# A change to a kernel

A Trainium2 kernel in Tile for eight cores. Each change is traced through the code before it is run; then its result is given, and at the end why.

## The inputs

From the reference program:

~~~python
kernel_name = 'mk_adaln_d1_jaxref_r8_046fdc'
~~~

The reference program's inputs, by name, type and shape, before any split over the cores:

~~~text
L0_attn_hidden_states: bfloat16 [2, 512, 512]
L0_attn_w_qa: bfloat16 [512, 192]
L0_attn_g_qa: bfloat16 [192]
L0_attn_w_qb: bfloat16 [192, 6144]
L0_attn_w_kva: bfloat16 [512, 128]
L0_attn_g_kva: bfloat16 [64]
L0_attn_w_kvb: bfloat16 [64, 8192]
L0_attn_w_o: bfloat16 [4096, 512]
L0_ffn_lora_A: bfloat16 [8, 16, 512]
L0_ffn_lora_B: bfloat16 [8, 512, 16]
L0_ffn_W: bfloat16 [512, 512]
L0_ffn_bias: bfloat16 [512]
L0_ffn_lora_weights: bfloat16 [8]
L0_c: bfloat16 [2, 512]
L0_wmod: bfloat16 [512, 3072]
~~~

## The kernel

This version passes the check below.

~~~python
import numpy as np
import ml_dtypes
import concourse.bass as bass
import concourse.tile as tile
from concourse import mybir
from concourse.libnrt import (
    TRN2_NUM_CORES_PER_NODE,
    PhysicalAddress,
    get_dma_mask_from_physical,
    logical_to_physical_core_id,
)
BF = mybir.dt.bfloat16
F32 = mybir.dt.float32
AF = mybir.ActivationFunctionType
ALU = mybir.AluOpType
NODE = TRN2_NUM_CORES_PER_NODE
QK = 192
LN_EPS = 1e-5
RMS_EPS = 1e-6
def input_shard_spec():
    heads = ("core_b", "hbm")
    return {
        "L0_attn_hidden_states": ("core_a", heads, None),
        "L0_attn_w_qb": (None, heads),
        "L0_attn_w_kvb": (None, heads),
        "L0_attn_w_o": (heads, None),
        "L0_c": ("core_a", None),
        "L0_ffn_W": (None, heads),
        "L0_ffn_lora_A": (None, None, heads),
    }
def _rope_tables():
    inv = 1.0 / 10000.0 ** (np.arange(0, 64, 2, dtype=np.float32) / 64.0)
    freqs = np.outer(np.arange(512, dtype=np.float32), inv).astype(np.float32)
    emb = np.concatenate([freqs, freqs], -1)
    cos = np.cos(emb)
    sin = np.sin(emb)
    sin[:, :32] *= -1.0
    return cos, sin
def _q_tables():
    cos, sin = _rope_tables()
    c2 = np.concatenate([cos.T, cos.T], 0)
    s2 = np.concatenate([sin.T, sin.T], 0)
    t = np.concatenate([c2, s2], 1)
    return np.concatenate([t.reshape(128, 2, 512)] * 2, 2).reshape(128, 2048).astype(ml_dtypes.bfloat16)
def _k_tables():
    cos, sin = _rope_tables()
    return np.concatenate([cos, sin], 1).astype(np.float32)
def _bits(mask):
    return [e for e in range(16) if mask >> e & 1]
def _legal(src, dst, engines):
    m = sum(1 << e for e in engines)
    assert get_dma_mask_from_physical(src, dst) & m == m
    return m
def _half_masks(src, dsts):
    far = [[0, 1, 2, 3, 4, 5], [8, 9, 10, 11, 6, 7]] if src & 1 == 0 else [[4, 5, 6, 7, 0, 1], [12, 13, 14, 15, 2, 3]]
    near = range(12, 16) if src & 1 == 0 else range(8, 12)
    return [_legal(src, d, near if d // 2 == src // 2 else far[d & 1]) for d in dsts]
def _all_masks(src, dsts):
    return [_legal(src, d, range(4 * ((d & 1) + 2 * (d // 2 == src // 2)), 4 * ((d & 1) + 2 * (d // 2 == src // 2)) + 4))
            for d in dsts]
def _chip(arm):
    base = arm.logical - arm.logical % 8
    phys = [logical_to_physical_core_id(lg % NODE, arm.node_id_4 & 1, trn_type="TRN2")
            for lg in range(base, base + 8)]
    return arm.logical % 8, phys
def _send(arm, phys, to, mask, src, dst, sem):
    return bass.RemoteDMATransfer(
        dma_engine_mask=mask, srcs=[src],
        dsts=[bass.Dst(dst, rid=arm.pa.rid, pnc=PhysicalAddress.from_phys(phys[to]).pnc, write_sem=sem)],
        alu_op=bass.HOSTGEN_ALU_COPY)
def kernel(tc, ins, outs):
    from contextlib import ExitStack
    with ExitStack() as st:
        _kernel(st, tc, ins, outs)
def _kernel(st, tc, ins, outs):
    nc = tc.nc
    ET = mybir.EngineType
    x_d = ins["L0_attn_hidden_states"]
    c_d = ins["L0_c"]
    wmod_d = ins["L0_wmod"]
    wqa_d = ins["L0_attn_w_qa"]
    wkva_d = ins["L0_attn_w_kva"]
    gqa_d = ins["L0_attn_g_qa"]
    gkva_d = ins["L0_attn_g_kva"]
    wqb_d = ins["L0_attn_w_qb"]
    wkvb_d = ins["L0_attn_w_kvb"]
    wo_d = ins["L0_attn_w_o"]
    la_d = ins["L0_ffn_lora_A"]
    lb_d = ins["L0_ffn_lora_B"]
    fw_d = ins["L0_ffn_W"]
    fb_d = ins["L0_ffn_bias"]
    lw_d = ins["L0_ffn_lora_weights"]
    out_d = outs[0]
    qt_const = nc.inline_tensor(_q_tables(), name="qtab")
    kt_const = nc.inline_tensor(_k_tables(), name="ktab")
    sb = st.enter_context(tc.sbuf_pool(name="sb", bufs=1))
    psS = st.enter_context(tc.psum_pool(name="psS", bufs=3))
    psA = st.enter_context(tc.psum_pool(name="psA", bufs=2))
    psO = st.enter_context(tc.psum_pool(name="psO", bufs=3))
    def T(shape, dt, name):
        return sb.tile(shape, dt, name=name)
    def PS(dt=F32):
        return psS.tile([128, 512 if dt == F32 else 1024], dt, name="ps_s", tag="s")
    def PA(dt=F32):
        return psA.tile([128, 512 if dt == F32 else 1024], dt, name="ps_a", tag="a")
    def PO(dt=F32):
        return psO.tile([128, 512 if dt == F32 else 1024], dt, name="ps_o", tag="o")
    x = T([128, 512], BF, "x")
    cT = T([128, 4], BF, "cT")
    wmC = T([128, 4, 512], BF, "wmC")
    wmS = T([128, 4, 512], BF, "wmS")
    wmM = T([128, 4, 512], BF, "wmM")
    wqa = T([128, 4, 192], BF, "wqa")
    wkva = T([128, 4, 128], BF, "wkva")
    wqb = T([96, 2, 8, 192], BF, "wqb")
    wkvb = T([128, 4, 256], BF, "wkvb")
    wo = T([128, 8, 512], BF, "wo")
    qtab = T([128, 2, 512], BF, "qtab")
    ktab = T([128, 128], F32, "ktab")
    gq_b = T([128, 192], BF, "gq_b")
    gk_b = T([128, 64], BF, "gk_b")
    lA = T([128, 128], BF, "lA")
    lB = [T([128, 8, 16], BF, "lB%d" % i) for i in range(4)]
    fW = T([128, 4, 128], BF, "fW")
    coef = T([128, 1], BF, "coef")
    fb = T([1, 512], BF, "fb")
    sndq = T([96, 256], BF, "sndq")
    sndk = T([128, 328], BF, "sndk")
    qv = T([96, 3, 256], BF, "qv")
    kv = T([128, 3, 328], BF, "kv")
    recv = [T([128, 3, 128], BF, "recv%d" % i) for i in range(4)]
    fin = [[T([128, 2, 256], BF, "fin%d%d" % (g, i)) for i in range(2)] for g in range(4)]
    part = [T([128, 4, 128], BF, "part%d" % i) for i in range(4)]
    res = [T([128, 256], BF, "res%d" % i) for i in range(2)]
    mods = T([128, 4, 4], F32, "mods")
    W2 = T([128, 4, 512], BF, "W2")
    crow = T([128, 512], BF, "crow")
    nc.vector.memset(crow[:], 0.0)
    cc = st.enter_context(tc.collective(
        replica_groups=[list(range(8))],
        shared_outs=[qv[:], kv[:], *[t[:] for t in recv], *[t[:] for f in fin for t in f], mods[:], W2[:], crow[:]], sems=16))
    st.enter_context(tc.manual_schedule(engines={ET.PE, ET.Activation, ET.DVE, ET.Pool, ET.SP}))
    def to_half(items, sems):
        for arm in tc.SwitchCoreId([ET.Pool], n=4 * NODE):
            rank, phys = _chip(arm)
            b0 = rank - rank % 4
            others = [b0 + (rank + j) % 4 for j in range(1, 4)]
            masks = _half_masks(phys[rank], [phys[o] for o in others])
            for (src, dst), sem in zip(items, sems):
                cc.remote_dma_fused([_send(arm, phys, o, m, src(j), dst(3 - j), sem.sem)
                                     for j, o, m in zip(range(1, 4), others, masks)])
    def to_all(items, sems):
        for arm in tc.SwitchCoreId([ET.Pool], n=4 * NODE):
            rank, phys = _chip(arm)
            b0 = rank - rank % 4
            masks = _all_masks(phys[rank], phys[b0:b0 + 4])
            for (src, dst), sem in zip(items, sems):
                cc.remote_dma_fused([_send(arm, phys, b0 + j, masks[j], src, dst(rank), sem.sem) for j in range(4)])
    def own(k, a, c):
        return sndk[:, a:c] if k == 0 else kv[:, k - 1, a:c]
    wm_v = wmod_d[:, :].rearrange("(p j) f -> p j f", p=128)
    nc.scalar.dma_start(out=cT[:], in_=c_d[0, :].rearrange("(p j) -> p j", p=128))
    nc.scalar.preload_act_table_set("natural_log_exp_and_others")
    nc.sync.dma_start(out=x[:], in_=x_d[0, :, :])
    nc.sync.dma_start(out=wmC[:, 0:2, :], in_=wm_v[:, 0:2, 512:1024])
    nc.sync.dma_start(out=wmC[:, 2:4, :], in_=wm_v[:, 2:4, 512:1024])
    nc.sync.dma_start(out=wmS[:, 0:2, :], in_=wm_v[:, 0:2, 0:512])
    nc.sync.dma_start(out=wmS[:, 2:4, :], in_=wm_v[:, 2:4, 0:512])
    nc.sync.dma_start(out=wqa[:], in_=wqa_d[:, :].rearrange("(p j) f -> p j f", p=128))
    nc.sync.dma_start(out=wkva[:], in_=wkva_d[:, :].rearrange("(p j) f -> p j f", p=128))
    nc.sync.dma_start(out=gq_b[:], in_=gqa_d[:].partition_broadcast(128))
    nc.sync.dma_start(out=fb[:], in_=fb_d[:].unsqueeze(0))
    nc.sync.dma_start(out=gk_b[:], in_=gkva_d[:].partition_broadcast(128))
    ident_t = T([128, 128], BF, "ident")
    ident = ident_t[:]
    ones = T([128, 128], BF, "ones")
    nc.vector.memset(ones[:], 1.0)
    nc.gpsimd.affine_select(out=ident, in_=ones[:], pattern=[[-1, 128]], base=0, channel_multiplier=1,
                            compare_op=ALU.is_equal, fill=0.0)
    pid = nc.gpsimd.partition_id()
    nc.gpsimd.dma_start(out=ktab[:], in_=kt_const[bass.ds((pid % 4) * 128, 128), :])
    eps = T([128, 2], F32, "eps")
    nc.vector.memset(eps[:, 0:1], LN_EPS)
    nc.vector.memset(eps[:, 1:2], 1e-18)
    hp = T([128, 2], F32, "hp")
    nc.vector.memset(hp[:], 0.5)
    sig = T([128, 4], F32, "sig")
    siluT = T([128, 4], BF, "siluT")
    silf = T([128, 4], F32, "silf")
    sil2 = T([128, 4, 2], BF, "sil2")
    def h4(ap):
        return ap.rearrange("p (h q) -> p q h", q=4)
    def modcols(ps, w):
        for j in range(4):
            for kc in range(4):
                nc.tensor.matmul(ps[:, kc:kc + 1], lhsT=w(j, kc), rhs=siluT[:, j:j + 1],
                                 start=(j == 0 and kc == 0), stop=(j == 3 and kc == 3))
    def gatecols(ps, n, w):
        for kc in range(4):
            for j in range(4):
                nc.tensor.matmul(ps[:, n + 2 * kc:n + 2 * kc + 2], lhsT=w(j, kc), rhs=sil2[:, j, :],
                                 start=(j == 0), stop=(j == 3))
    def warm(n, w):
        for _ in range(n):
            nc.tensor.matmul(w[:, 0:128], lhsT=ident, rhs=ones[:], start=True, stop=True)
    mc = PA()
    s6a = T([128, 6], F32, "s6a")
    mv = T([128, 2], F32, "mv1")
    rs = T([128, 1], F32, "rs1")
    xn = T([128, 512], BF, "xn")
    hT = T([128, 4, 128], BF, "hT")
    sa = T([128, 4], F32, "sa")
    ca1 = T([128, 4], F32, "ca1")
    nc.vector.bn_stats(s6a[:], x[:])
    nc.scalar.activation(sig[:], cT[:], AF.Exp, scale=-1.0)
    nc.vector.tensor_scalar(sig[:], sig[:], 1.0, None, ALU.add)
    nc.vector.bn_aggr(mv[:], s6a[:])
    nc.vector.reciprocal(sig[:], sig[:])
    nc.scalar.activation(rs[:], mv[:, 1:2], AF.Ln, bias=eps[:, 0:1])
    nc.scalar.activation(rs[:], rs[:], AF.Exp, scale=-0.5)
    nc.vector.tensor_tensor(siluT[:], cT[:], sig[:], ALU.mult)
    nc.vector.tensor_scalar(xn[:], x[:], mv[:, 0:1], rs[:, 0:1], ALU.subtract, ALU.mult)
    nc.vector.memset(wqb[:, 0, 0, 0:2], 0.0)
    nc.sync.dma_start(out=wqb[:], in_=wqb_d[:, :].rearrange("(k p) (h c) -> p k h c", p=96, h=8))
    for e in range(2):
        nc.sync.dma_start(out=wkvb[64 * e:64 * e + 64, :, :],
                          in_=wkvb_d[:, :].rearrange("l (r e c) -> e l r c", r=4, e=2)[e])
    xT = T([128, 4, 128], BF, "xT")
    xtp = PO(BF)
    for hc in range(4):
        nc.tensor.transpose(xtp[:, hc * 128:(hc + 1) * 128], x[:, hc * 128:(hc + 1) * 128], ident)
    nc.scalar.copy(xT[:], xtp[:, 0:512].rearrange("p (h t) -> p h t", h=4))
    modcols(mc, lambda j, kc: h4(wmC[:, j, :])[:, kc, :])
    nc.vector.tensor_scalar(ca1[:], mc[:, 0:4], 1.0, None, ALU.add)
    xps = [PO(BF), PO(BF)]
    for j in (0, 2, 1, 3):
        nc.tensor.transpose(xps[j // 2][:, (j % 2) * 128:(j % 2 + 1) * 128], h4(xn[:])[:, j, :], ident)
    ms = PA()
    modcols(ms, lambda j, kc: h4(wmS[:, j, :])[:, kc, :])
    nc.vector.tensor_copy(sa[:], ms[:, 0:4])
    for j in range(4):
        src = xps[j // 2][:, (j % 2) * 128:(j % 2 + 1) * 128]
        if j < 2:
            nc.vector.tensor_scalar(hT[:, j, :], src, ca1[:, j:j + 1], sa[:, j:j + 1], ALU.mult, ALU.add)
        else:
            nc.scalar.activation(hT[:, j, :], src, AF.Identity, scale=ca1[:, j:j + 1], bias=sa[:, j:j + 1])
    nc.gpsimd.dma_start(out=coef[:], in_=lw_d[:].unsqueeze(1).to_broadcast([8, 16]))
    pid_v = nc.vector.partition_id()
    sel = T([128, 128], BF, "sel")
    sod = T([128, 128], BF, "sod")
    selo = T([128, 1], F32, "selo")
    selc = T([128, 1], F32, "selc")
    nc.vector.tensor_reduce(selc[:], ident_t[:, 0:8].rearrange("p (a b) -> p a b", b=2)[:, :, 0],
                            mybir.AxisListType.X, ALU.add)
    nc.vector.tensor_copy(sel[:], selc[:].to_broadcast([128, 128]))
    nc.vector.tensor_reduce(selo[:], ident_t[:, 0:8].rearrange("p (a b) -> p a b", b=2)[:, :, 1],
                            mybir.AxisListType.X, ALU.add)
    nc.vector.tensor_copy(sod[:], selo[:].to_broadcast([128, 128]))
    nc.vector.memset(sndk[:], 1.0)
    nc.vector.tensor_tensor(silf[:], cT[:], sig[:], ALU.mult)
    nc.vector.tensor_copy(sil2[:, :, 0], siluT[:])
    nc.vector.tensor_tensor(sil2[:, :, 1], silf[:], siluT[:], ALU.subtract)
    z2 = PA()
    z = PA()
    for j in (0, 2, 1, 3):
        nc.tensor.matmul(z2[:, 0:64], lhsT=hT[:, j, :], rhs=wkva[:, j, 64:128], start=(j == 0), stop=(j == 3))
        nc.tensor.matmul(z[:, 0:192], lhsT=hT[:, j, :], rhs=wqa[:, j, :], start=(j == 0), stop=False)
        nc.tensor.matmul(z[:, 192:256], lhsT=hT[:, j, :], rhs=wkva[:, j, 0:64], start=False, stop=(j == 3))
    wp = PS()
    warm(9, wp)
    zq, zk, zr = z[:, 0:192], z[:, 192:256], z2[:, 0:64]
    ssq = T([128, 2], F32, "ssq")
    junk = T([128, 256], BF, "junk")
    rinv = T([128, 2], F32, "rinv")
    kin = T([128, 192], BF, "kin")
    qc = T([128, 192], BF, "qc")
    kr1 = T([128, 64], F32, "kr1")
    kr2 = T([128, 64], F32, "kr2")
    wqT = T([128, 8, 2, 96], BF, "wqT")
    wkT = T([128, 8, 64], BF, "wkT")
    wvT = T([128, 4, 2, 64], BF, "wvT")
    nc.gpsimd.memset(wvT[0:1, 0, 0, :], 0.0)
    nc.gpsimd.dma_start(out=qtab[:], in_=qt_const[:, :].rearrange("p (a t) -> p a t", a=2)[
        :, :, bass.ds((pid % 4) * 128, 512)])
    WA = T([96, 2, 8, 64], BF, "WA")
    WR = T([96, 2, 8, 64], BF, "WR")
    WB = T([96, 2, 2, 64], BF, "WB")
    nc.scalar.activation(junk[:, 0:192], zq, AF.Square, scale=192.0 ** -0.5, accum_out=ssq[:, 0:1])
    nc.scalar.activation(junk[:, 192:256], zk, AF.Square, scale=64.0 ** -0.5, accum_out=ssq[:, 1:2])
    nc.vector.tensor_tensor(kr1[:], zr, ktab[:, 0:64], ALU.mult)
    nc.vector.tensor_tensor(kr2[:, 0:32], zr[:, 32:64], ktab[:, 64:96], ALU.mult)
    nc.vector.tensor_tensor(kr2[:, 32:64], zr[:, 0:32], ktab[:, 96:128], ALU.mult)
    nc.vector.tensor_tensor(kin[:, 64:128], kr1[:], kr2[:], ALU.add)
    nc.gpsimd.tensor_tensor(rinv[:], ssq[:], hp[:], ALU.pow)
    nc.vector.tensor_scalar(rinv[:], rinv[:], RMS_EPS, None, ALU.add)
    nc.vector.reciprocal(rinv[:], rinv[:])
    nc.vector.scalar_tensor_tensor(qc[:], zq, rinv[:, 0:1], gq_b[:], ALU.mult, ALU.mult)
    nc.vector.scalar_tensor_tensor(
        kin[:].rearrange("p (a c) -> p a c", a=3)[:, 0:3:2, :], zk.unsqueeze(1).to_broadcast([128, 2, 64]),
        rinv[:, 1:2], gk_b[:].unsqueeze(1).to_broadcast([128, 2, 64]), ALU.mult, ALU.mult)
    for k in range(2):
        nc.gpsimd.tensor_copy(WB[:, k, :, 0:32], wqb[:, k, 0:2, 160:192])
        nc.gpsimd.tensor_copy(WB[:, k, :, 32:64], wqb[:, k, 0:2, 128:160])
    def wq_half(half):
        ps = PS(BF)
        pv = ps[:, 0:768].rearrange("p (h k c) -> p h k c", h=4, k=2)
        for h in range(4):
            for k in range(2):
                nc.tensor.transpose(pv[:, h, k, :], wqb[:, k, 4 * half + h, 0:128], ident[0:96, 0:96])
        nc.scalar.copy(wqT[:, 4 * half:4 * half + 4, :, :], pv)
    wq_half(0)
    wq_half(1)
    tq = PO(BF)
    for k in range(2):
        nc.tensor.transpose(tq[0:96, k * 128:(k + 1) * 128], qc[:, k * 96:(k + 1) * 96], ident)
    tk = PO(BF)
    for e in range(2):
        nc.tensor.transpose(tk[:, e * 128:e * 128 + 128], kin[:, 64 - 64 * e:192 - 64 * e], ident)
    ps = PA(BF)
    for r in range(4):
        nc.tensor.transpose(ps[:, r * 128:(r + 1) * 128], wkvb[:, r, 0:128], ident)
    nc.scalar.copy(wkT[:], ps[:, 0:512].rearrange("p (h l) -> p h l", h=8))
    nc.vector.tensor_copy(sndq[:], tq[0:96, 0:256])
    nc.vector.tensor_copy(sndk[:, 0:256], tk[:, 0:256])
    nc.vector.tensor_copy(sndk[:, 256:320], kin[:, 0:64])
    for k in range(2):
        nc.vector.tensor_copy(WR[:, k, :, :], wqb[:, k, :, 128:192])
    to_half([(lambda j: sndq[:], lambda s: qv[:, s, :]), (lambda j: sndk[:], lambda s: kv[:, s, :])],
            [cc.sems[5], cc.sems[0]])
    nc.gpsimd.dma_start(out=wmM[:], in_=wmod_d[:, bass.ds((pid % 4) * 512 + 1024, 512)].rearrange(
        "(p j) f -> p j f", p=128))
    nc.gpsimd.memset(wo[0:1, 0, 0:2], 0.0)
    def load_wo(rs):
        for r in rs:
            nc.sync.dma_start(out=wo[:, 2 * r:2 * r + 2, :],
                              in_=wo_d[256 * r:256 * r + 256, :].rearrange("(h p) f -> p h f", p=128))
    load_wo([0, 1])
    def wv_trans():
        ps = PS(BF)
        for r in range(4):
            nc.tensor.transpose(ps[:, r * 128:(r + 1) * 128], wkvb[:, r, 128:256], ident)
        pv = ps[:, 0:512].rearrange("p (r e l) -> p r e l", r=4, e=2)
        nc.scalar.copy(wvT[:], pv)
    Q = T([128, 8, 512], BF, "Q")
    O = T([128, 4, 8, 64], BF, "O")
    OT = T([128, 4, 512], BF, "OT")
    L = T([128, 8, 4], F32, "L")
    Wvo = T([128, 4, 512], BF, "Wvo")
    ga = T([128, 4], F32, "ga")
    Ps = {}
    def qmm(dst, w, r, part=None):
        for o in range(2):
            if part not in (None, o):
                continue
            for k in range(2):
                rhs = sndq[:, k * 128:(k + 1) * 128] if o == 0 else qv[:, :, k * 128:(k + 1) * 128]
                nc.tensor.matmul(dst[:, 0:128] if o == 0 else dst[:, 128:512],
                                 lhsT=w[:, k, 2 * r:2 * r + 2, :].rearrange("p h c -> p (h c)"), rhs=rhs,
                                 start=(k == 0 and o == (part or 0)), stop=(k == 1 and o == 1))
    def qrope(r, first=None):
        t = sb.tile([128, 2, 512], BF, name="t12", tag="t12", bufs=2)
        c = slice(0, 512)
        if first:
            c = slice(128, 512)
            nc.vector.tensor_tensor(t[:, :, 0:128], first[:, 0:256].rearrange("p (a t) -> p a t", a=2),
                                    qtab[:, :, 0:128], ALU.mult)
            yield
        op = ALU.subtract if r > 0 else ALU.add
        if r > 0:
            rr = PA()
            qmm(rr, WR, r)
            u = sb.tile([128, 512], BF, name="u", tag="u", bufs=2)
            nc.vector.tensor_tensor(u[:], rr[:, :], qtab[:, 1, :], ALU.mult)
            nc.vector.tensor_tensor(t[:, 0, :], rr[:, :], qtab[:, 0, :], ALU.mult)
            for i in range(4):
                nc.sync.dma_start(out=t[32 * i:32 * i + 32, 1, :], in_=u[32 * (i ^ 1):32 * (i ^ 1) + 32, :])
            yield
        else:
            rr, b = PA(), PO()
            qmm(rr, WR, r, 1 if first else None)
            qmm(b, WB, r, 1 if first else None)
            nc.vector.tensor_tensor(t[:, 0, c], rr[:, c], qtab[:, 0, c], ALU.mult)
            nc.vector.tensor_tensor(t[:, 1, c], b[:, c], qtab[:, 1, c], ALU.mult)
        eng = nc.gpsimd if r > 1 else nc.vector
        eng.tensor_tensor(Q[0:64, 2 * r, :], t[0:64, 0, :], t[0:64, 1, :], op)
        eng.tensor_tensor(Q[64:128, 2 * r + 1, :], t[64:128, 0, :], t[64:128, 1, :], op)
    def qlat(r):
        a = PO() if r in (1, 2) else PA()
        qmm(a, WA, r)
        yield
        nc.scalar.copy(Q[64:128, 2 * r, :], a[64:128, :])
        (nc.scalar.copy if r == 0 else nc.vector.tensor_copy)(Q[0:64, 2 * r + 1, :], a[0:64, :])
    def S(h, half):
        if half == 0:
            Ps[h] = sb.tile([128, 4, 512], BF, name="P", tag="P", bufs=3)
        for kt in range(2 * half, 2 * half + 2):
            s = PS()
            nc.tensor.matmul(s[:], lhsT=own(kt, 128 * (h % 2), 128 + 128 * (h % 2)), rhs=Q[:, h, :], start=True, stop=True)
            nc.scalar.activation(Ps[h][:, kt, :], s[:], AF.Exp, scale=QK ** -0.5)
    def PV(h):
        P = Ps.pop(h)
        o = PO()
        ov = o[:, 0:260].rearrange("p (q f) -> p q f", q=4)
        for qt in range(4):
            for kt in range(4):
                nc.tensor.matmul(ov[:, qt, :], lhsT=P[:, kt, qt * 128:(qt + 1) * 128],
                                 rhs=own(kt, 256, 321), start=(kt == 0), stop=(kt == 3))
        nc.vector.reciprocal(L[:, h, :], ov[:, :, 64])
        nc.vector.tensor_tensor(O[:, :, h, :], ov[:, :, 0:64],
                                L[:, h, :].unsqueeze(2).to_broadcast([128, 4, 64]), ALU.mult)
    def otrans(r):
        ps = PO(BF)
        for qt in range(4):
            nc.tensor.transpose(ps[:, qt * 128:(qt + 1) * 128],
                                O[:, qt, 2 * r:2 * r + 2, :].rearrange("p e l -> p (e l)"), ident)
        nc.vector.tensor_copy(OT[:, r, :], ps[:, 0:512])
    def wvo(r):
        ps = PO()
        for e in range(2):
            nc.tensor.matmul(ps[64 * e:64 * e + 64, :], lhsT=wvT[:, r, e, :], rhs=wo[:, 2 * r + e, :],
                             start=True, stop=True)
        nc.vector.tensor_copy(Wvo[:, r, :], ps[:])
    def gatecol(src, dst, tag):
        sg = T([128, 4], F32, "sg" + tag)
        mg = T([128, 4], F32, "mg" + tag)
        nc.vector.tensor_scalar(sg[:], src, 0.0, 0.5, ALU.is_ge, ALU.subtract)
        nc.scalar.activation(mg[:], src, AF.Abs, scale=2.0)
        nc.vector.scalar_tensor_tensor(dst, mg[:], 0.5, sg[:], ALU.max, ALU.mult)
    def acc(ps, hc, rs):
        for r in rs:
            nc.tensor.matmul(ps[:, 0:512], lhsT=Wvo[:, r, hc * 128:(hc + 1) * 128], rhs=OT[:, r, :],
                             start=(r == 0), stop=(r == 3))
    def evac(ps, hc):
        dst = part[hc][:, 1:4, :]
        src = ps[:, 128:512].rearrange("p (j t) -> p j t", j=3)
        if hc != 1:
            nc.scalar.mul(dst, src, ga[:, hc:hc + 1])
        else:
            nc.vector.tensor_scalar(dst, src, ga[:, hc:hc + 1], None, ALU.mult)
    def evac_own(ps, hc):
        nc.vector.scalar_tensor_tensor(part[hc][:, 0, :], ps[:, 0:128], ga[:, hc:hc + 1], xT[:, hc, :],
                                       ALU.mult, ALU.add)
    cb1 = T([128, 1], F32, "cb1")
    gb = T([128, 4], F32, "gb")
    cs = T([128, 2], BF, "cs")
    fbz = T([128, 4, 2], BF, "fbz")
    crowm = T([2, 512], BF, "crowm")
    mine = T([128, 4], F32, "mine")
    dg = T([128, 4, 128], BF, "dg")
    BT = T([128, 512], BF, "BT")
    W2u = T([128, 512], BF, "W2u")
    W2m = T([128, 512], BF, "W2m")
    coef2 = T([128, 1], F32, "coef2")
    nc.vector.memset(fbz[:], 0.0)
    def mod_mine():
        g = PO()
        gatecols(g, 0, lambda j, kc: wmM[:, j, kc * 128:(kc + 1) * 128])
        for oc in range(4):
            nc.tensor.matmul(g[:, 8 + oc:9 + oc], lhsT=fb[0:1, oc * 128:(oc + 1) * 128], rhs=ones[0:1, 0:1],
                             start=True, stop=True)
        nc.vector.tensor_reduce(mine[:], g[:, 0:8].rearrange("p (k c) -> p k c", c=2), mybir.AxisListType.X, ALU.add)
        nc.vector.tensor_scalar(fbz[:, :, 0], g[:, 8:12], 0.25, None, ALU.mult)
        to_all([(mine[:], lambda r: mods[:, r % 4, :])], [cc.sems[6]])
        cc.wait_inc(cc.sems[6], 16, acquire=[mods[:]])
    def gates():
        gatecol(mods[:, 3, :], gb[:], "b")
        gatecol(mods[:, 0, :], ga[:], "a")
        nc.vector.tensor_tensor(dg[:], ident.unsqueeze(1).to_broadcast([128, 4, 128]),
                                gb[:].unsqueeze(2).to_broadcast([128, 4, 128]), ALU.mult)
        nc.vector.tensor_copy(cs[:, 0:1], mods[:, 1, bass.ds(pid_v % 4, 1)])
        nc.vector.tensor_scalar(cb1[:], mods[:, 2, bass.ds(pid_v % 4, 1)], 1.0, None, ALU.add)
        nc.vector.tensor_scalar(cs[:, 1:2], cb1[:], -1.0 / 512, None, ALU.mult)
        nc.vector.tensor_scalar(coef2[:], coef[:], 2.0, None, ALU.mult)
    def w_bt():
        ps = PO()
        for oc in range(4):
            nc.tensor.matmul(ps[:, oc * 128:(oc + 1) * 128], lhsT=lB[oc][:].rearrange("p n r -> p (n r)"),
                             rhs=dg[:, oc, :], start=True, stop=True)
        nc.vector.tensor_scalar(BT[:], ps[:], coef2[:, 0:1], None, ALU.mult)
    def w_eff():
        ps = PO()
        nc.tensor.matmul(ps[:], lhsT=lA[:], rhs=BT[:], start=True, stop=False)
        for oc in range(4):
            nc.tensor.matmul(ps[:, oc * 128:(oc + 1) * 128], lhsT=fW[:, oc, :],
                             rhs=dg[:, oc, :], start=False, stop=(oc == 3))
        nc.vector.tensor_copy(W2u[:], ps[:])
        nc.vector.tensor_scalar(W2m[:], W2u[:], cb1[:, 0:1], None, ALU.mult)
    def w_rows():
        ps = PO()
        nc.tensor.matmul(ps[0:2, :], lhsT=cs[:], rhs=W2u[:], start=True, stop=False)
        for oc in range(4):
            nc.tensor.matmul(ps[0:2, oc * 128:(oc + 1) * 128], lhsT=fbz[:, oc, :], rhs=dg[:, oc, :],
                             start=False, stop=(oc == 3))
        nc.vector.tensor_copy(crowm[:], ps[0:2, :])
        to_all([(W2m[:], lambda r: W2[:, r % 4, :]),
                 (crowm[:], lambda r: crow[2 * (r % 4):2 * (r % 4) + 2, :])], [cc.sems[7], cc.sems[7]])
        cc.wait_inc(cc.sems[7], 32, acquire=[W2[:], crow[:]])
    own0 = PS()
    wp = PO()
    warm(4, wp)
    for i, w in enumerate((WR, WB)):
        for k in range(2):
            nc.tensor.matmul(own0[:, 128 * i:128 * i + 128], lhsT=w[:, k, 0:2, :].rearrange("p h c -> p (h c)"),
                             rhs=sndq[:, k * 128:(k + 1) * 128], start=(i == 0 and k == 0), stop=(i == 1 and k == 1))
    rope0 = qrope(0, own0)
    next(rope0)
    for k, cp in ((0, nc.vector.tensor_copy), (1, nc.scalar.copy)):
        mps = PS()
        for h in range(8):
            nc.tensor.matmul(mps[0:96, (h ^ 1) * 64:(h ^ 1) * 64 + 64],
                             lhsT=wqT[:, h, k, :], rhs=wkT[:, h, :], start=True, stop=True)
        cp(WA[:, k, :, :], mps[0:96, :].rearrange("p (h c) -> p h c", h=8))
    cc.wait_inc(cc.sems[5], 16, acquire=[qv[:]])
    next(rope0, None)
    list(qlat(0))
    rope1 = qrope(1)
    next(rope1)
    load_wo([2, 3])
    lat1 = qlat(1)
    next(lat1)
    cc.wait_inc(cc.sems[0], 16, acquire=[kv[:]])
    S(0, 0)
    next(lat1, None)
    rope2 = qrope(2)
    next(rope2)
    nc.sync.dma_start(out=fW[:], in_=fw_d[:, :].rearrange("(c p) f -> p c f", p=128))
    for oc in range(4):
        nc.sync.dma_start(out=lB[oc][:], in_=lb_d[:, oc * 128:(oc + 1) * 128, :].rearrange("n p r -> p n r"))
    nc.sync.dma_start(out=lA[:], in_=la_d[:, :, :].rearrange("n r f -> (n r) f"))
    S(0, 1)
    lat2 = qlat(2)
    next(lat2)
    S(1, 0)
    next(lat2, None)
    next(rope1, None)
    wv_trans()
    PV(0)
    mod_mine()
    S(1, 1)
    rope3 = qrope(3)
    next(rope3)
    next(rope2, None)
    wvo(0)
    S(2, 0)
    PV(1)
    S(2, 1)
    list(qlat(3))
    wvo(1)
    next(rope3, None)
    S(3, 0)
    otrans(0)
    PV(2)
    S(3, 1)
    wvo(2)
    a01 = [PA(), PA()]
    S(4, 0)
    for hc in range(2):
        acc(a01[hc], hc, [0])
    gates()
    PV(3)
    S(4, 1)
    wvo(3)
    S(5, 0)
    PV(4)
    otrans(1)
    S(5, 1)
    w_bt()
    S(6, 0)
    for hc in range(2):
        acc(a01[hc], hc, [1])
    w_eff()
    PV(5)
    S(6, 1)
    w_rows()
    S(7, 0)
    otrans(2)
    PV(6)
    S(7, 1)
    for hc in range(2):
        acc(a01[hc], hc, [2])
    a23 = [PS(), None]
    v2 = T([128, 512], F32, "v2")
    cwb = T([128, 512], BF, "cwb")
    W2c = [T([128, 512], BF, "W2c%d" % i) for i in range(4)]
    acc(a23[0], 2, range(1))
    cwp = PS()
    nc.tensor.matmul(cwp[:], lhsT=sod[:], rhs=crow[:], start=True, stop=True)
    nc.scalar.copy(cwb[:], cwp[:])
    PV(7)
    for kc in (2, 3):
        nc.gpsimd.tensor_tensor(W2c[kc][:], W2[:, kc, :], cwb[:], ALU.add)
    acc(a23[0], 2, range(1, 3))
    a23[1] = PS()
    acc(a23[1], 3, range(1))
    LO, HI = 1e-30, 1e30
    lc = T([128, 32], F32, "lc")
    bad = T([128, 32], BF, "bad")
    flag = T([1, 1], mybir.dt.int32, "flag")
    Lf = L[:].rearrange("p h q -> p (h q)")
    nc.vector.tensor_scalar(lc[:], Lf, LO, HI, ALU.max, ALU.min)
    nc.vector.tensor_tensor(bad[:], lc[:], Lf, ALU.not_equal)
    nc.vector.tensor_tensor(W2c[0][:], W2[:, 0, :], cwb[:], ALU.add)
    otrans(3)
    acc(a23[1], 3, [1, 2])
    nc.vector.tensor_tensor(W2c[1][:], W2[:, 1, :], cwb[:], ALU.add)
    bps = PO()
    nc.tensor.matmul(bps[0:1, 0:32], lhsT=ones[:, 0:1], rhs=bad[:], start=True, stop=True)
    nc.vector.tensor_reduce(flag[:], bps[0:1, 0:32], mybir.AxisListType.X, ALU.max)
    for hc in range(4):
        acc((a01 + a23)[hc], hc, [3])
        if hc < 2:
            evac((a01 + a23)[hc], hc)
    redo = nc.values_load(flag[0:1, 0:1], engines=[ET.PE, ET.Activation, ET.DVE, ET.Pool, ET.SP],
                          skip_runtime_bounds_check_because="only compared with zero")
    Pf = T([128, 512], BF, "Pf")
    PfT = T([128, 4, 128], BF, "PfT")
    nmx = T([128, 1], F32, "nmx")
    li = T([128, 1], F32, "li")
    with tc.If(redo != 0, preferred_fallthrough_block=False):
        with tc.For_i(0, 4, 1, hint_engines=()) as r:
            with tc.For_i(0, 4, 1, hint_engines=()) as qt:
                for e in range(2):
                    s = PO()
                    off = 128 * e
                    nc.tensor.matmul(s[:, 0:128],
                                     lhsT=Q[:].rearrange("p h t -> p (h t)")[:, bass.ds(r * 1024 + qt * 128 + e * 512, 128)],
                                     rhs=sndk[:, off:off + 128], start=True, stop=False)
                    nc.tensor.matmul(s[:, 128:512],
                                     lhsT=Q[:].rearrange("p h t -> p (h t)")[:, bass.ds(r * 1024 + qt * 128 + e * 512, 128)],
                                     rhs=kv[:, :, off:off + 128], start=False, stop=True)
                    nc.vector.tensor_reduce(nmx[:], s[:, 0:512], mybir.AxisListType.X, ALU.max)
                    nc.vector.tensor_scalar(nmx[:], nmx[:], -QK ** -0.5, None, ALU.mult)
                    nc.scalar.activation(Pf[:], s[:, 0:512], AF.Exp, scale=QK ** -0.5, bias=nmx[:, 0:1])
                    tp = PO(BF)
                    for kt in range(4):
                        nc.tensor.transpose(tp[:, kt * 128:(kt + 1) * 128], Pf[:, kt * 128:(kt + 1) * 128], ident)
                    nc.vector.tensor_copy(PfT[:], tp[:, 0:512].rearrange("p (k q) -> p k q", k=4))
                    o = PO()
                    for kt in range(4):
                        nc.tensor.matmul(o[:, 0:65], lhsT=PfT[:, kt, :], rhs=own(kt, 256, 321),
                                         start=(kt == 0), stop=(kt == 3))
                    nc.vector.reciprocal(li[:], o[:, 64:65])
                    nc.vector.tensor_scalar(
                        O[:].rearrange("p q h l -> p (q h l)")[:, bass.ds(qt * 512 + r * 128 + e * 64, 64)],
                        o[:, 0:64], li[:, 0:1], None, ALU.mult)
        for r in range(4):
            otrans(r)
        for hc in range(4):
            acc((a01 + a23)[hc], hc, range(4))
            if hc < 2:
                evac((a01 + a23)[hc], hc)
    for hc in range(2, 4):
        evac((a01 + a23)[hc], hc)
    for hc in range(4):
        evac_own((a01 + a23)[hc], hc)
    rsem = [cc.sems[i] for i in (1, 2, 8, 9)]
    to_half([(lambda j, p=part[hc]: p[:, j, :], lambda s, d=recv[hc]: d[:, s, :]) for hc in range(4)], rsem)
    v2p = PO()
    nc.tensor.matmul(v2p[:], lhsT=sel[:], rhs=crow[:], start=True, stop=True)
    nc.scalar.copy(v2[:], v2p[:])
    x2T = [T([128, 128], BF, "x2T%d" % i) for i in range(4)]
    x2 = [T([128, 256], F32, "x2%d" % i) for i in range(2)]
    s6 = T([128, 4, 6], F32, "s6b")
    mv2 = T([128, 2], F32, "mv2")
    rs2 = T([128, 1], F32, "rs2")
    y = PS()
    xs = [PA(), PA(), PS()]
    x2p = [PO(), PO(), PS(), PO()]
    def cols(ps, hc):
        return ps[hc % len(ps)][:, (hc // len(ps)) * 128:(hc // len(ps) + 1) * 128]
    def t_in(hc):
        cc.wait_inc(rsem[hc], 16, acquire=[recv[hc][:]])
        for s in range(4):
            nc.tensor.matmul(cols(xs, hc), lhsT=ident, rhs=recv[hc][:, s, :] if s < 3 else part[hc][:, 0, :],
                             start=(s == 0), stop=(s == 3))
        nc.scalar.copy(x2T[hc][:], cols(xs, hc))
    def t_last():
        nc.tensor.matmul(cols(x2p, 3), lhsT=part[3][:, 0, :], rhs=ident, start=True, stop=False)
        nc.tensor.matmul(cols(xs, 3), lhsT=ident, rhs=part[3][:, 0, :], start=True, stop=False)
        cc.wait_inc(rsem[3], 16, acquire=[recv[3][:]])
        for s in range(3):
            nc.tensor.matmul(cols(x2p, 3), lhsT=recv[3][:, s, :], rhs=ident, start=False, stop=(s == 2))
        nc.vector.bn_stats(s6[:, 3, :], cols(x2p, 3))
        for s in range(3):
            nc.tensor.matmul(cols(xs, 3), lhsT=ident, rhs=recv[3][:, s, :], start=False, stop=(s == 2))
        nc.scalar.copy(x2T[3][:], cols(xs, 3))
    def t_tok(hc):
        nc.tensor.matmul(cols(x2p, hc), lhsT=x2T[hc][:], rhs=ident, start=True, stop=True)
        nc.vector.bn_stats(s6[:, hc, :], cols(x2p, hc))
    def t_x2(hc):
        nc.vector.tensor_tensor(x2[hc // 2][:, (hc % 2) * 128:(hc % 2) * 128 + 128], cols(x2p, hc),
                                v2[:, hc * 128:(hc + 1) * 128], ALU.add)
    def t_y(hc):
        nc.tensor.matmul(y[:], lhsT=x2T[hc][:], rhs=W2c[hc][:], start=(hc == 0), stop=(hc == 3))
    t_in(0)
    t_in(1)
    t_tok(0)
    t_x2(0)
    t_in(2)
    t_tok(1)
    t_x2(1)
    t_y(0)
    t_tok(2)
    t_y(1)
    t_last()
    t_y(2)
    nc.vector.bn_aggr(mv2[:], s6[:])
    t_y(3)
    nc.scalar.activation(rs2[:], mv2[:, 1:2], AF.Ln, bias=eps[:, 0:1])
    nc.scalar.activation(rs2[:], rs2[:], AF.Exp, scale=-0.5)
    t_x2(2)
    t_x2(3)
    for half in range(2):
        nc.vector.scalar_tensor_tensor(res[half][:], y[:, half * 256:(half + 1) * 256], rs2[:, 0:1],
                                       x2[half][:], ALU.mult, ALU.add)
    fsem = [[cc.sems[3], cc.sems[4]]] + [[cc.sems[10 + 2 * i], cc.sems[11 + 2 * i]] for i in range(3)]
    for arm in tc.SwitchCoreId([ET.Pool, ET.SP, ET.Activation], n=4 * NODE):
        rank, phys = _chip(arm)
        mask = get_dma_mask_from_physical(phys[rank], phys[0])
        mask = sum(1 << e for e in _bits(mask)[:8])
        g = [0, 2, 1, 3][rank // 2]
        if rank > 0:
            for half in range(2):
                cc.remote_dma_fused([_send(arm, phys, 0, mask, res[half][:], fin[g][half][:, rank % 2, :],
                                           fsem[g][half].sem)])
            continue
        def out_rows(r, n, half):
            return out_d[r // 4, r % 4 * 128:r % 4 * 128 + 128 * n, half * 256:(half + 1) * 256].rearrange(
                "(c p) f -> p c f", p=128)
        for half in range(2):
            (nc.sync if half == 0 else nc.scalar).dma_start(out=out_rows(0, 1, half), in_=res[half][:].unsqueeze(1))
        for i, (g, half) in enumerate([(0, 0), (0, 1), (1, 0), (1, 1), (2, 0), (3, 0), (2, 1), (3, 1)]):
            c = 1 if g == 0 else 0
            cc.wait_inc(fsem[g][half], 8 * (2 - c), acquire=[fin[g][half][:]])
            (nc.sync if i % 2 == 0 else nc.scalar).dma_start(
                out=out_rows([0, 4, 2, 6][g] + c, 2 - c, half), in_=fin[g][half][:, c:2, :])
~~~

## The check

Each version is built for the chip and then run in the instruction-level simulator with its race detector on. The run must end, and the outputs must be finite and agree with the reference within bounds. A version can fail by a data race, a semaphore race, a deadlock, NaN or inf, wrong values, a read of memory that it has not written, or a refusal by the build. The simulator fills memory that was never written with NaN and refuses most reads of bytes that still belong to an earlier tile. Tile gives a tile its slot at its first write; tiles of one tag take their slots in the order in which the code first writes them, while other ready work may be reordered; a deadlock over slots is found when the kernel is built.

## Change 1, to the kernel above

~~~diff
--- before.py
+++ after.py
@@ -706,8 +706,7 @@
     t_y(2)
     nc.vector.bn_aggr(mv2[:], s6[:])
     t_y(3)
-    nc.scalar.activation(rs2[:], mv2[:, 1:2], AF.Ln, bias=eps[:, 0:1])
-    nc.scalar.activation(rs2[:], rs2[:], AF.Exp, scale=-0.5)
+    nc.gpsimd.tensor_scalar(rs2[:], mv2[:, 1:2], LN_EPS, -0.5, ALU.add, ALU.pow)
     t_x2(2)
     t_x2(3)
     for half in range(2):
~~~

### Trace

1. The diff has one hunk. Two ScalarE instructions on `rs2` (`AF.Ln` with `bias=eps[:, 0:1]`, then `AF.Exp` with `scale=-0.5`) become one Pool instruction, `nc.gpsimd.tensor_scalar(rs2[:], mv2[:, 1:2], LN_EPS, -0.5, ALU.add, ALU.pow)`. It touches `rs2` [128, 1] and `mv2[:, 1:2]` [128, 1]. No PSUM bank, semaphore index, pool tag or loop changes.

2. Arithmetic. The old pair gives exp(-0.5 * ln(var + 1e-5)) = (var + 1e-5)^-0.5. In `tensor_scalar` the first scalar goes with the first op, as in `nc.vector.tensor_scalar(xn[:], x[:], mv[:, 0:1], rs[:, 0:1], ALU.subtract, ALU.mult)`, which computes (x - mean) * rs. The new line therefore computes (var + 1e-5) ** -0.5. With var = 1 both give about 0.999995; with var = 0 both give about 316.2. Could the order be reversed to var ** -0.5 + eps? The `xn` line closes that: op0 is applied with scalar 0 first.

3. NaN from the power. A negative base would be needed. `mv2[:, 1:2]` is the variance from `nc.vector.bn_aggr(mv2[:], s6[:])`, column 1, the same column read as variance in `mv[:, 1:2]`. A variance is non-negative up to rounding, and 1e-5 is added before the power. The base stays positive and finite.

4. Memory legality. GpSimd cannot access PSUM, as the Trainium skill's "PSUM — Partial Sum Buffer" states. `mv2 = T([128, 2], F32, "mv2")` and `rs2 = T([128, 1], F32, "rs2")` come from `sb`, the SBUF pool, so no PSUM operand arises. Both are F32, and the input starts 4 bytes in, a multiple of the element size.

5. Instruction legality. `ALU.pow` already runs on Pool in `nc.gpsimd.tensor_tensor(rinv[:], ssq[:], hp[:], ALU.pow)`, so the op exists on that engine for fp32 SBUF data. That line is a two-tensor form, with 0.5 in a tile; the new one uses an immediate exponent and fuses an add. Does Pool accept pow as the second op of `tensor_scalar`? The Trainium skill does not say, and no printed line shows a Pool `tensor_scalar`. This remains as a residual doubt towards a build refusal, with no line that establishes one.

6. First writes. Who fills `mv2` before Pool reads it? `bn_aggr` on DVE, in program order before the new line. `s6` is complete: `t_tok(0)`, `t_tok(1)`, `t_tok(2)` write `s6[:, 0..2, :]`, and `t_last` writes `s6[:, 3, :]`. `rs2` now has one writer over all 128 partitions and its column. Its readers are the two `scalar_tensor_tensor` lines with `rs2[:, 0:1]`, after it in code.

7. Ordering between engines. The chain is DVE to Pool to DVE, formerly DVE to ACT to DVE. Tile traces reads and writes of tiles and emits the waits, and `manual_schedule` names Pool among its engines; `rinv` already crosses Pool and DVE the same way. A stale read between Q7 cores needs a Pool instruction reading partitions that another core wrote; here the input was written by DVE and each partition is read in place. The suspected race closes.

8. Deadlock on the Pool queue. Before the new line Pool issues `to_half` for `part` onto `rsem`; after it comes `SwitchCoreId([ET.Pool, ET.SP, ET.Activation], ...)`. Pool waits for `bn_aggr`, which waits for `t_last` and `cc.wait_inc(rsem[3], 16, ...)`. Each peer's send precedes its own new line, so no core's send waits for this result. The later Pool sends of `res[half]` already need `rs2` through DVE. No cycle arises.

9. Neighbours on ACT and DVE. The removed ACT lines carried no `wait_inc`. `nc.scalar.copy(x2T[3][:], cols(xs, 3))` is now the last ACT compute before its DMA work, which starts with `res` from DVE. On DVE, `t_x2(2)` and `t_x2(3)` use neither `mv2` nor `rs2`. `eps[:, 0:1]` is still used by the first LayerNorm, so nothing dangles. Port sharing between DVE and GpSimd is a lock that the Trainium skill's "SBUF — State Buffer" describes as blocking, a cost in time and not in values.

10. Weighing. The values, order and memory checks all close. The riskiest new access is Pool's read of `mv2[:, 1:2]`, closed by the preceding `nc.vector.bn_aggr(mv2[:], s6[:])` and Tile's dependency on it. The only open point is whether the builder takes the immediate form of pow on Pool; a refusal would be met before anything else. The forecast is a pass.

Verdict before the run: it passes the check (chance of passing: 83 in 100).

### Result

The version was refused by the build.

~~~text
AssertionError: tensor_scalar on nc.gpsimd: op0=add and op1=pow must each be one of bypass, add, subtract, mult, max, min, is_equal, is_gt, is_ge, is_le, is_lt, the Pool engine's TENSOR_SCALAR op set (neuron-cc: NCC_IXCG966 "Instruction engine check failed (Pool)"; a bit-vector op pair is a Vector-engine-only form there, NCC_IBIR766). not_equal and the bit-vector ops run on nc.vector.tensor_scalar; divide, pow, mod and abs_max on neither engine's tensor_scalar
~~~

## Trying a fix

The message refuses `tensor_scalar` on `nc.gpsimd` with op0=add and op1=pow: `add` is in the Pool op set that it lists, `pow` is not, and it rules `pow` out on `nc.vector.tensor_scalar` as well. The one added line brings this about by passing `ALU.pow` as second op with the immediate -0.5. Step 5 left this form in doubt; its printed precedent, the `rinv` line, is a `tensor_tensor`. No other printed line uses pow in a `tensor_scalar`. A repair that keeps Pool's power in place of ScalarE's Ln and Exp must supply the exponent as a tensor. `hp` already holds 0.5 in SBUF, so adding LN_EPS, raising to 0.5 on Pool and taking the reciprocal on DVE gives (var + 1e-5) ** -0.5 through printed forms only.

~~~diff
--- before.py
+++ after.py
@@ -707,5 +707,7 @@
     nc.vector.bn_aggr(mv2[:], s6[:])
     t_y(3)
-    nc.gpsimd.tensor_scalar(rs2[:], mv2[:, 1:2], LN_EPS, -0.5, ALU.add, ALU.pow)
+    nc.vector.tensor_scalar(rs2[:], mv2[:, 1:2], LN_EPS, None, ALU.add)
+    nc.gpsimd.tensor_tensor(rs2[:], rs2[:], hp[:, 0:1], ALU.pow)
+    nc.vector.reciprocal(rs2[:], rs2[:])
     t_x2(2)
     t_x2(3)
~~~

The refused form is gone: pow runs as a Pool `tensor_tensor` on F32 SBUF operands, as for `rinv`. `hp` is filled once with 0.5 and never rewritten. `rs2` now passes DVE, Pool, DVE in place, and Tile orders each hand-over. The base is at least about 1e-5, so the reciprocal is finite. No new tile or semaphore is needed. The remaining risk is a second fault hidden by the refusal, which looks small. Chance of passing: 94 in 100.

The patched version passed the check.

The pass confirms that the power builds as a Pool `tensor_tensor` and that the outputs stay within bounds; the patched version was not run on a chip. The patch cures the fault and keeps the change's aim, since ScalarE no longer computes `rs2`. It gives up the single fused instruction: the add and a new reciprocal run on DVE, with a hand-over to Pool and back between them.

## Why change 1 failed

The deciding rule is the Pool engine's own op set for `tensor_scalar`, given by the builder's assertion, and both ops of the instruction have to lie in it. Before the change ScalarE's Ln and Exp formed the power of the variance, and the kernel's Pool power was a `tensor_tensor`, which that assertion does not cover. Data, order and memory play no part.

On a chip. The build refuses this version, so no program exists and nothing reaches a chip.

The trace in hindsight. Step 5 met the right question, whether Pool accepts pow as the second op of `tensor_scalar`, and left it as a residual doubt. It noted itself that the `rinv` line is a two-tensor form, so that line could not close the doubt. Step 10 then forecast a pass with that point open, and that forecast was wrong.

The printed code held a hint. The `rinv` line spends a tile, `hp`, filled by `nc.vector.memset(hp[:], 0.5)`, on a constant exponent, and the next line adds `RMS_EPS` in a separate `nc.vector.tensor_scalar`. A constant exponent would fit an immediate if the `tensor_scalar` form took pow. The code suggests this without proving it; the op list itself appears only in the message. The patched version follows this printed pattern.

Step 8 says Pool waits through `cc.wait_inc(rsem[3], 16, ...)`. That call executes nothing and holds no engine; the wait falls on the later readers of `recv[3]`, the matmuls in `t_last`, and reaches Pool through `bn_stats` and `bn_aggr`. Its conclusion of no cycle stands.

To carry over. When a change moves arithmetic to a `tensor_scalar`, check each of its ops against the op set of that instruction on that engine; the message rules pow out of `tensor_scalar` on Pool and on the Vector engine alike. A power accepted in `tensor_tensor` on the same engine does not show that `tensor_scalar` accepts it.
